# A change to a kernel

A Trainium2 kernel in raw Bass. Each change is traced through the code before it is run; then its result is given, and at the end why.

## The inputs

The reference program's inputs, by name, type and shape:

~~~text
x: float32 [3125, 64]
src: int32 [100000]
dst: int32 [100000]
edge_attr_32: float32 [100000, 32]
edge_attr_64: float32 [100000, 64]
L0_gnn_W1: float32 [5, 64, 128]
L0_gnn_b1: float32 [5, 128]
L0_gnn_W2: float32 [5, 128, 64]
L0_gnn_b2: float32 [5, 64]
L0_gnn_We1: float32 [5, 32, 64]
L0_gnn_be1: float32 [5, 64]
L0_gnn_We2: float32 [5, 64, 64]
L0_gnn_be2: float32 [5, 64]
L0_gnn_res_w: float32 [5]
L0_gnn_dot_scale: float32 [5]
L0_gnn_ln_g: float32 [5, 64]
L0_gnn_ln_b: float32 [5, 64]
L1_gnn_weight: float32 [64, 64]
L1_gnn_bias: float32 [64]
L2_gnn_l1_wq: float32 [64, 128]
L2_gnn_l1_bq: float32 [128]
L2_gnn_l1_wk: float32 [64, 128]
L2_gnn_l1_bk: float32 [128]
L2_gnn_l1_wv: float32 [64, 128]
L2_gnn_l1_bv: float32 [128]
L2_gnn_l1_ws: float32 [64, 64]
L2_gnn_l1_bs: float32 [64]
L2_gnn_l2_wq: float32 [64, 128]
L2_gnn_l2_bq: float32 [128]
L2_gnn_l2_wk: float32 [64, 128]
L2_gnn_l2_bk: float32 [128]
L2_gnn_l2_wv: float32 [64, 128]
L2_gnn_l2_bv: float32 [128]
L2_gnn_l2_ws: float32 [64, 64]
L2_gnn_l2_bs: float32 [64]
~~~

## The kernel

This version passes the check below. Parts that the changes do not touch are left out, as marked.

~~~python
from contextlib import ExitStack
import concourse.bass as bass
from concourse import mybir
ALU = mybir.AluOpType
ACT = mybir.ActivationFunctionType
F32 = mybir.dt.float32
BF16 = mybir.dt.bfloat16
I32 = mybir.dt.int32
U32 = mybir.dt.uint32
U16 = mybir.dt.uint16
U8 = mybir.dt.uint8
F8 = mybir.dt.float8e4
AX_X = mybir.AxisListType.X
P = 128
N = 3125
D = 64
E = 100000
DA = 32
LAYERS = 5
# ... lines 20 to 23 left out
EP = 125
ET = E // EP
GT = 8
QUAD = 4
# ... lines 28 to 33 left out
IDS = D + LAYERS * D
ROW = IDS + 2
# ... lines 36 to 42 left out
JB = 4
IB = ET // JB
CC = 20
NCHUNK = IB // CC
CS = 8
SR = 4
QT = IB // CS
QN = JB * QT
PL = -(-LAYERS // 2)
KEEPS = 5
# ... lines 53 to 57 left out
G_LAG, S_LAG = 1, 5
# ... lines 59 to 71 left out
class Chain:
    def __init__(self, eng, sem, base=0):
        self.eng, self.sem, self.base, self.n = eng, sem, base, 0
    def __call__(self, ins):
        self.n += 1
        ins.then_inc(self.sem, 1)
        self.eng.wait_ge(self.sem, self.base + self.n)
def graph_kernel(nc, x_in, src_in, dst_in, a32_in, a64_in, w1_in, b1_in, w2_in, b2_in, we1_in, be1_in,
                 we2_in, be2_in, resw_in, dots_in, lng_in, lnb_in, gw_in, gb_in, conv_in, out):
    with ExitStack() as ctx:
        def sb(name, shape, dt=F32):
            return ctx.enter_context(nc.sbuf_tensor(name, shape, dt))
        def sem(name):
            return ctx.enter_context(nc.semaphore(name))
# ... lines 86 to 98 left out
        onesb = sb("onesb", [P, P], BF16)
# ... lines 100 to 114 left out
        step2 = sb("step2", [P, 3])
# ... lines 116 to 118 left out
        ps = ctx.enter_context(nc.psum_tensor("ps", [P, 4096], F32))
        def carver(at=0):
            at = [at]
            def carve(*shape, dt=F32):
# ... lines 123 to 125 left out
                words = -(-n * {F32: 4, I32: 4, U32: 4, BF16: 2, U16: 2, U8: 1}[dt] // 4)
                v = big[:, at[0]:at[0] + words]
                at[0] += words
                assert at[0] <= BIG, (at[0], BIG)
                if dt != F32:
                    v = v.bitcast(dt)
                if len(shape) == 2:
                    v = v.rearrange("p (a b) -> p a b", a=shape[0])
                if len(shape) == 3:
                    v = v.rearrange("p (a b c) -> p a b c", a=shape[0], b=shape[1])
                return v
            carve.at = at
            return carve
        carve = carver()
        valid = carve(TILES, dt=BF16)
        b_base = carve.at[0]
        src_i = carve(ET, dt=I32)
        dst_i = carve(ET, dt=I32)
        tmp_i = carve(ET, dt=I32)
        after = carver(b_base)
        we1 = after(PL, P)
# ... lines 147 to 155 stand in the diff
        key = carve(ET)
        blk = carve(ET)
        cnt = carve(IB, W)
        shared = carve.at[0]
        ohv = [carve(JB * CC, 32, dt=BF16) for _ in range(2)]
        ohw = [carve(JB * CC, W + 1, dt=BF16) for _ in range(2)]
        carve = carver(shared)
        keyb = carve(2, CS * EP)
        blkb = carve(2, CS * EP, dt=BF16)
        lhot = carve(2, CS * EP + 4, dt=BF16)
        tabh = carve(IB + 1, 2, W, dt=BF16)
        keyS = carve(len(KEYS), EP)
        blkS = carve(len(KEYS), EP + 1, dt=BF16)
        stage = carve(SR, CS, ROW)
        attr = carve(SR, CS, DA)
        sidx = carve(SR, CS, dt=U32)
        late = carve.at[0]
        slotf = carve(ET)
        rank = carve(ET)
        first = carve(ET)
        junk = carve(TILES)
        junk2 = carve(CS, 2 * W)
        tmpk = carve(TILES)
        assert carve.at[0] - late >= (IB + 1) * W
# ... lines 180 to 206 left out
        assert 3 * TILES <= 5 * CS * EP
# ... lines 208 to 212 left out
        assert under.at[0] <= cnt_base + IB * W
# ... lines 214 to 227 left out
        assert carve.at[0] <= BIG - TILES // 2
# ... lines 229 to 235 left out
        c_base = carve.at[0]
# ... lines 237 to 249 left out
        assert carve.at[0] <= BIG - TILES // 2
# ... lines 251 to 257 left out
        assert carve.at[0] <= BIG - TILES // 2
# ... lines 259 to 275 left out
        assert carve.at[0] <= BIG - TILES // 2
        def bank(b, n=1):
            return ps[:, b * 512:(b + n) * 512]
        pacc = bank(0, 4)
        pA, pB, pC, pD = bank(4), bank(5), bank(6), bank(7)
# ... lines 281 to 283 left out
        ended = sem("ended")
        const_ready = sem("const_ready")
        p_chain = sem("p_chain")
        v_chain = sem("v_chain")
        x_loaded = sem("x_loaded")
        ids_loaded = sem("ids_loaded")
        tail_zeroed = sem("tail_zeroed")
        keys_ready = sem("keys_ready")
        key_turned = sem("key_turned")
        key_kept = sem("key_kept")
        key_stored = sem("key_stored")
        hots_made = sem("hots_made")
        counted = sem("counted")
        count_kept = sem("count_kept")
        sum_made = sem("sum_made")
        crossed = sem("crossed")
        key_loaded = [sem(f"key_loaded{r}") for r in range(2)]
        lhot_made = sem("lhot_made")
        looked = sem("looked")
        ranked = sem("ranked")
        slot_ready = sem("slot_ready")
# ... lines 305 to 312 stand in the diff
        e_biased = sem("e_biased")
        e_act = sem("e_act")
        e_down = sem("e_down")
        e_kept = sem("e_kept")
        stage_ready = sem("stage_ready")
        rows_sent = [sem(f"rows_sent{r}") for r in range(SR)]
        acc_ready = sem("acc_ready")
        acc_summed = sem("acc_summed")
        acc_read = sem("acc_read")
        row_loaded = [sem(f"row_loaded{r}") for r in range(RING)]
        row_pooled = [sem(f"row_pooled{r}") for r in range(RING)]
        cmat_zeroed = sem("cmat_zeroed")
        ids_masked = sem("ids_masked")
        hots_ready = sem("hots_ready")
        half_done = sem("half_done")
        dst_stored = [sem(f"dst_stored{r}") for r in range(2)]
        ohs_kept = sem("ohs_kept")
        dq_kept = sem("dq_kept")
        unpacked_stored = [sem(f"unpacked_stored{r}") for r in range(2)]
        c_added = [sem(f"c_added{m}") for m in range(GT)]
        total_made = sem("total_made")
# ... lines 334 to 404 left out
        def barrier(eng, name):
            eng.drain().then_inc(ended, 1)
            eng.wait_ge(ended, 5 * (PHASES.index(name) + 1))
        PE, DVE, SP = mybir.EngineType.PE, mybir.EngineType.DVE, mybir.EngineType.SP
# ... lines 409 to 419 left out
        def row_of(v, w):
            return v.rearrange("(o f) -> o f", o=1).to_broadcast([P, w])
        def over(v, n):
            return v.unsqueeze(2).to_broadcast([v.shape[0], v.shape[1], n])
        def each(v, n):
            return v.unsqueeze(1).to_broadcast([v.shape[0], n, v.shape[1]])
# ... lines 426 to 451 left out
        def past(i, k):
            return not isinstance(i, int) or i >= k
        def chunk(t, j, k):
            return t + (j + k) // JB, (j + k) % JB
# ... lines 456 to 463 left out
        def load_ids(eng, v, r, lo, hi, landed):
            for j in range(lo, hi):
                eng.dma_start(rowst[:, r, j, :], rows[bass.ds(v[r * (hi - lo) + j - lo], P), IDS:ROW]).then_inc(landed[r], 16)
        def halves(v, top):
            return [y.with_bounds(min_val=0, max_val=top) for x in v for y in (x & 0xFFFF, x >> 16)]
        def blocks(engine, at):
            _, v = nc.values_load_multi_w_load_instructions(
                pairs[0:1, :, :].rearrange("o a b -> o (a b)")[0:1, bass.ds(at * (GT // 2), GT)], engines=(engine,),
# ... lines 472 to 479 left out
        def bucket_of(engine, at):
            _, v = nc.values_load_multi_w_load_instructions(
                bucket[0:1, bass.ds(at * (GT // 2), GT)], engines=(engine,), min_val=0,
                max_val=((W * W - 1) << 16) + W * W - 1, skip_runtime_bounds_check_because=CLAMPED)
            return halves(v, W * W - 1)
        @block.sync
        def _(sp):
            sp.dma_start(src_i[0:EP, :], src_in.rearrange("(p t) -> p t", p=EP)).then_inc(ids_loaded, 16)
            sp.dma_start(dst_i[0:EP, :], dst_in.rearrange("(p t) -> p t", p=EP)).then_inc(ids_loaded, 16)
            a64_v = a64_in.rearrange("(p t) f -> p t f", p=EP)
            a32_v = a32_in.rearrange("(p t) f -> p t f", p=EP)
            def load_stage(t, j):
                tiles = bass.ds(j * IB + t * CS, CS)
                sp.dma_start(stage[0:EP, j, :, 0:D], a64_v[:, tiles, :]).then_inc(stage_loaded[j], 16)
                sp.dma_start(attr[0:EP, j, :, :], a32_v[:, tiles, :]).then_inc(stage_loaded[j], 16)
            for j in range(JB):
                load_stage(0, j)
            sp.wait_ge(const_ready, 1)
            sp.dma_start(rows[E:ROWS, :], zrow[0:P, :]).then_inc(tail_zeroed, 16)
            sp.wait_ge(keys_ready, 1)
            flat1 = we1.rearrange("p a b -> p (a b)")
            for c in range(4):
                sp.dma_start(flat1[c * DA:(c + 1) * DA, 0:LAYERS * D].rearrange("p (l f) -> p l f", l=LAYERS),
                             we1_in.rearrange("l a b -> a l b")).then_inc(edge_weights, 16)
            for l in range(LAYERS):
# ... lines 505 to 511 stand in the diff
                sp.dma_start(blkT[a:b, :], blkS[0:b - a, k, 0:EP]).then_inc(key_stored, 16)
            sp.wait_ge(key_stored, 32 * len(KEYS))
            sp.wait_ge(counted, NCHUNK)
            keyT_v = keyT.rearrange("(q c) p -> q (c p)", c=CS)
            blkT_v = blkT.rearrange("(q c) p -> q (c p)", c=CS)
            def load_keys(t, j):
                r = j % 2
                own = bass.ds(j * QT + t, 1)
                sp.dma_start(keyb[0:EP, r, :], keyT_v[own, :].to_broadcast([EP, CS * EP])).then_inc(key_loaded[r], 16)
                sp.dma_start(blkb[:, r, :], blkT_v[own, :].to_broadcast([P, CS * EP])).then_inc(key_loaded[r], 16)
            load_keys(0, 0)
            load_keys(0, 1)
            def feed(t, j):
                i = t * JB + j
                if not past(i, QN - 2):
                    sp.wait_ge(ranked, i + 1)
                    hold(sp)
                    load_keys(*chunk(t, j, 2))
                if past(i, 1) and not past(i, QN - 3):
                    sp.wait_ge(rows_sent[(j - 1) % JB], (t + (j - 1) // JB) * (16 * CS) + 16 * CS)
                    hold(sp)
                    load_stage(*chunk(t, j, 3))
            def feed_more(t, j):
# ... lines 535 to 537 left out
                load_keys(*chunk(t, j, 2))
                sp.wait_ge(rows_sent[(j - 1) % JB], (t + (j - 1) // JB) * (16 * CS) + 16 * CS)
                hold(sp)
                load_stage(*chunk(t, j, 3))
            for j in range(JB):
                feed(0, j)
            with sp.Fori(1, QT - 1) as t:
                for j in range(JB):
                    feed_more(t, j)
            for j in range(JB):
                feed(QT - 1, j)
            for j in range(JB):
                sp.wait_ge(rows_sent[j], QT * 16 * CS)
# ... lines 551 to 619 left out
            with sp.Fori(0, LAYERS) as l:
# ... lines 621 to 628 left out
                for k, v in enumerate((resw_in, dots_in)):
                    sp.dma_start(cols[:, 2 + k:3 + k], layer(v).rearrange("(o u) -> o u", u=1).to_broadcast([P, 1])).then_inc(weights, 16)
                for k, v in enumerate((b2_in, lng_in, lnb_in)):
                    sp.dma_start(rowb[:, k, :], layer(v).to_broadcast([P, D])).then_inc(weights, 16)
# ... lines 633 to 660 left out
            load_pass(LAYERS * NG, slice(0, D))
# ... lines 662 to 666 left out
        def _(pool):
            chain = Chain(pool, p_chain)
            pool.memset(zerob[:, :], 0.0)
            pool.memset(onesb[:, :], 1.0)
# ... lines 671 to 687 left out
            pool.drain().then_inc(const_ready, 1)
            with pool.Fori(0, QT) as t:
                for j in range(JB):
# ... lines 691 to 693 left out
                    for c in range(CS):
                        pool.indirect_dma_start(
                            out=rows[:, :], out_offset=bass.IndirectOffsetOnAxis(ap=sidx[0:EP, j, c:c + 1], axis=0),
                            in_=stage[0:EP, j, c, :], in_offset=None).then_inc(rows_sent[j], 16)
# ... lines 698 to 700 left out
            def mask_ids(t, r):
# ... lines 702 to 704 left out
                if past(i, 2):
# ... lines 706 to 708 left out
                pool.tensor_tensor(dstl[:, span], rowst[:, r, :, 1], valid[:, span], ALU.mult)
                for k in range(2):
                    last = pool.tensor_tensor(idm[:, r % 2, k * GT:(k + 1) * GT], rowst[:, r, :, k], valid[:, span], ALU.mult)
# ... lines 712 to 732 left out
            pool.drain().then_inc(const_ready, 1)
# ... lines 734 to 749 left out
                edges(l * NG, bass.ds(l * D + D, D))
            barrier(pool, "L0")
            for name in PHASES[3:]:
                barrier(pool, name)
            edges(LAYERS * NG, slice(0, D))
        @block.scalar
        def _(act):
            for k, (a, b) in enumerate(KEYS):
                act.wait_ge(key_turned, 2 * k + 1)
                act.copy(keyS[0:b - a, k, :], pC[0:b - a, 0:EP]).then_inc(key_kept, 1)
                act.wait_ge(key_turned, 2 * k + 2)
                act.copy(blkS[0:b - a, k, 0:EP], pD[0:b - a, 0:EP]).then_inc(key_kept, 1)
            for s in range(NCHUNK):
                act.wait_ge(counted, s + 1)
                act.copy(cnt[:, s * CC:(s + 1) * CC, :], pAB[s % 2][:, 0:CC * W].rearrange("p (c w) -> p c w", c=CC)).then_inc(count_kept, 1)
            act.wait_ge(edge_weights, 16 * EDGE_DMAS)
            ups = ps[:, 0:2048].rearrange("p (b f) -> p b f", b=4)
            def bias(t, j, p):
                at = (t * JB + j) * 3 + p
                n = P if p < 2 else D
                act.wait_ge(e_up, at + 1)
# ... lines 771 to 787 stand in the diff
                i = t * JB + j
                act.wait_ge(attr_turned, i + 1)
                if past(i, 2):
                    act.wait_ge(e_up, i * 3 - 3)
# ... lines 792 to 813 stand in the diff
                i = t * U + r
                if past(i, 2):
                    act.wait_ge(unpacked_stored[r % 2], t * 32 + 16 * (r // 2))
                for h in range(2):
                    act.wait_ge(half_done, i * 2 + (h + 1))
                    hold(act)
                    for k in range(2):
                        at = h * 2 + k
                        act.activation(ohsT[:, r % 2, at * 512:(at + 1) * 512].bitcast(F8), bank(at), ACT.Copy, saturate=False,
                                       accum_out=dqr[:, r * 4 + at:r * 4 + at + 1]).then_inc(ohs_kept, 1)
                if r == U - 1:
                    act.wait_ge(ohs_kept, i * 4 + 4)
                    act.copy(dq.rearrange("p q k -> p (q k)")[:, bass.ds(t * (4 * U), 4 * U)], dqr).then_inc(dq_kept, 1)
                    act.wait_ge(dq_kept, t + 1)
            def more_ids(t, r, v):
                act.wait_ge(ids_masked, t * U + (r + 1))
                hold(act)
                load_ids(act, v, r, *ACT_SHARE, row_loaded)
            v = starts(SCALAR, 0, *ACT_SHARE)
            for r in range(RING):
                load_ids(act, v, r, *ACT_SHARE, row_loaded)
# ... lines 835 to 855 left out
            def copy_turned(first):
                for k, (a, b) in enumerate(CHUNKS):
                    act.wait_ge(n_turned, first + (k + 1))
                    act.copy(xT[:, a * P:b * P], pT[k % 2][0:D, 0:(b - a) * P]).then_inc(n_copied, 1)
            def table_parts(nth, all_ready):
                act.wait_ge(tab_ready, all_ready)
                act.copy(tabp[0], tab).then_inc(tab_hi, 1)
                act.wait_ge(tab_res, nth + 1)
                act.copy(tabp[1], tres).then_inc(tab_mid, 1)
            def upper(s, base, positive):
                if s.lag(2).live():
# ... lines 867 to 872 left out
                    else:
                        act.copy(parts[:, g.r, 0, :], msg[:, g.r % 2, :]).then_inc(hi_ready, 1)
            def middle(s, base):
                if s.live(3):
                    g = s.lag(3)
                    act.wait_ge(res_ready, base + g.i + 1)
                    act.copy(parts[:, g.r, 1, :], res[:, g.r % 2, :]).then_inc(mid_ready, 1)
# ... lines 880 to 910 left out
            def find_over(w, c):
# ... lines 912 to 914 left out
                span = slice(c * CW, (c + 1) * CW)
                act.activation(over_full[w % 2][:, span], craw[w % RAW][:, span], ACT.Relu, bias=step2[:, 2:3]).then_inc(over_made, 1)
            def log_counts(w, c):
# ... lines 918 to 920 left out
                span = slice(c * CW, (c + 1) * CW)
                act.activation(lnc[w % 2][:, span], cfull[w % 2][:, span], ACT.Ln, scale=2.0, bias=tiny[:, 0:1]).then_inc(ln_made, 1)
            def keep_counts(w, k):
                tau = w * TURNS + k
                if k % 2 == 0:
# ... lines 926 to 929 left out
                    act.copy(ct[:, tau % CTS, 0:n], bank(tau % 4)[:, 0:n]).then_inc(ct_kept_a, 1)
# ... lines 931 to 944 left out
            for n in range(2):
# ... lines 946 to 953 left out
                def exps(w, h):
                    at = n * W + w
                    act.wait_ge(bias_ready, at + 1)
                    act.activation(sm[:, w % 2, h, :], sm[:, w % 2, h, :], ACT.Exp, bias=nbias[:, w % 2, h:h + 1],
                                   accum_out=den[:, w % 2, h:h + 1]).then_inc(exp_made, 1)
                def keep_turned(w, slot):
                    tau = (n * W + w) * SLOTS + slot
                    if tau % 2:
# ... lines 962 to 966 left out
                        act.copy(pt[:, tau % 4, 0:cols_n], bank(4 + tau % 2)[:, 0:cols_n]).then_inc(p_kept_a, 1)
# ... lines 968 to 977 left out
            edge_pass(LAYERS * NG, True, slice(0, D))
            root(LAYERS + 4)
        @block.tensor
        def _(pe):
            pe.wait_ge(const_ready, 1)
            pe.wait_ge(keys_ready, 1)
            for k, (a, b) in enumerate(KEYS):
                for m, (src, to) in enumerate(((key, pC), (blk, pD))):
                    if k:
                        pe.wait_ge(key_kept, 2 * k - 1 + m)
                    pe.transpose(to[0:b - a, 0:EP], src[0:EP, a:b], ident[0:EP, 0:EP]).then_inc(key_turned, 1)
            for s in range(NCHUNK):
                pe.wait_ge(hots_made, s + 1)
                if s >= 2:
                    pe.wait_ge(count_kept, s - 1)
                for j in range(JB):
                    for c in range(CC):
                        last = pe.matmul(pAB[s % 2][32 * j:32 * j + 32, c * W:(c + 1) * W], ohv[s % 2][0:EP, j * CC + c, :],
                                         ohw[s % 2][0:EP, j * CC + c, 0:W], start=True, stop=True)
                last.then_inc(counted, 1)
            pe.wait_ge(sum_made, 1)
            pe.wait_ge(key_kept, 2 * len(KEYS))
            pe.matmul(pC[:, 0:W], sumj, csum, start=True, stop=True)
            pe.matmul(pC[:, 32:32 + W], prej, csum, start=True, stop=True).then_inc(crossed, 1)
# ... lines 1002 to 1008 stand in the diff
                if past(i, 1):
                    pe.wait_ge(attr_kept, i)
                own = attr[0:EP, j, :, :].rearrange("p c f -> p (c f)")
                for k in range(2):
                    last = pe.transpose(bank(7)[:, k * EP:(k + 1) * EP], own[:, k * P:(k + 1) * P], ident[0:EP, 0:EP])
                last.then_inc(attr_turned, 1)
            def look_up(t, j):
                i = t * JB + j
                pe.wait_ge(lhot_made, i + 1)
                if past(i, 1):
                    pe.wait_ge(slot_ready, i)
                for c in range(CS):
                    last = pe.matmul(bank(6)[:, c * 2 * W:(c + 1) * 2 * W], lhot[:, j % 2, c * EP:c * EP + P],
                                     tabh.rearrange("p i k w -> p (i k w)")[:, bass.ds(t * (CS * 2 * W) + c * 2 * W, 2 * W)], start=True, stop=True)
                last.then_inc(looked, 1)
            def edge_up(t, j, p):
                at = (t * JB + j) * 3 + p
                n = P if p < 2 else D
                if past(at, 1):
                    pe.wait_ge(e_biased, at)
                for c in range(4):
                    last = pe.matmul(bank(c)[0:n, 0:2 * EP], we1[c * DA:(c + 1) * DA, p, 0:n], attT[c * DA:(c + 1) * DA, j % 2, :],
                                     start=True, stop=True)
                last.then_inc(e_up, 1)
            def edge_down(t, j, p):
                i = t * JB + j
                n = P if p < 2 else D
                for h in range(2 if p < 2 else 1):
                    m = 2 * p + h
                    if past(i, 1) or m >= 2:
                        pe.wait_ge(e_kept, i * KEEPS + (0, -1, 1, 2, 3)[m])
# ... lines 1040 to 1052 stand in the diff
                look_up(t, j)
                i = t * JB + j
                pe.wait_ge(attr_kept, i + 1)
                edge_up(t, j, 0)
                if past(i, 1):
                    edge_down(*chunk(t, j, -1), 2)
                edge_up(t, j, 1)
                edge_down(t, j, 0)
                edge_up(t, j, 2)
                edge_down(t, j, 1)
            for j in range(JB):
                sort_step(0, j)
            with pe.Fori(1, QT) as t:
                for j in range(JB):
                    sort_step(t, j)
            edge_down(QT - 1, JB - 1, 2)
            pe.wait_ge(acc_ready, 1)
            for k, (src, at) in enumerate(((acc3[1], 0), (acc3[2], 3), (acc3[0], 0), (acc4, 3))):
                if k >= 2:
                    pe.wait_ge(acc_read, k - 1)
                for c in range(3):
                    a, b = c * 512, min((c + 1) * 512, TILES)
                    last = pe.matmul(bank(at + c)[:, 0:b - a], ones, src[:, a:b], start=True, stop=True)
                last.then_inc(acc_summed, 1)
            barrier(pe, "sorted")
            def count_group(t, r):
                i = t * U + r
                for h in range(2):
                    pe.wait_ge(hots_ready, i * 2 + (h + 1))
                    if past(i, 1):
                        pe.wait_ge(ohs_kept, i * 4 + (2 * h - 2))
                        pe.wait_ge(c_added[4 * h + 3], i)
                    for j in range(4):
                        m = 4 * h + j
                        for k in range(2):
                            pe.matmul(bank(2 * h + k)[:, j * P:(j + 1) * P], ohS[:, r % 2, m, k * P:(k + 1) * P], identb[:, :], start=True, stop=True)
                        last = pe.matmul(bank(4 + 2 * h + j // 2)[:, j % 2 * 2 * P:(j % 2 + 1) * 2 * P], ohD[:, r % 2, m, :], ohS[:, r % 2, m, :], start=True, stop=True)
# ... lines 1090 to 1097 left out
            pe.matmul(bank(0)[:, 0:W], onesf, degin[:, :], start=True, stop=True).then_inc(total_made, 1)
# ... lines 1099 to 1107 left out
            def open_sums():
                for b in range(4):
                    pe.matmul(bank(b), zerob[:, :], zerob[:, 0:1].to_broadcast([P, 512]), start=True, stop=False, skip_group_check=True)
# ... lines 1111 to 1116 left out
            def gather(g, j):
                q = j // QUAD
                for k in range(2):
                    at = ((q * 2 + k) * QUAD + j % QUAD) * P
                    for c in range(3):
                        last = pe.matmul(pG[g.r][:, j * D:(j + 1) * D], ohsR[:, g.r, at:at + P].bitcast(F8),
# ... lines 1123 to 1129 left out
            def scatter(g, j, w):
                for c in range(3):
                    last = pe.matmul(pacc[:, bass.ds(w[j], D)], hot[:, g.r, j * P:(j + 1) * P], parts[:, g.r, c, j * D:(j + 1) * D],
                                     start=False, stop=False, skip_group_check=True)
                return last
            def turn_over(s, w, base, nth):
                to, of = s.lag(S_LAG), s.lag(G_LAG)
                if s.live(S_LAG):
                    scatter_ready(to, base, nth)
                if s.live(G_LAG):
                    gather_ready(of, base, nth)
                for j in range(GT):
                    if s.live(G_LAG):
                        got = gather(of, j)
                    if s.live(S_LAG):
                        put = scatter(to, j, w)
                if s.live(G_LAG):
                    got.then_inc(gathered, 1)
                if s.live(S_LAG):
                    put.then_inc(scattered, 1)
            with pe.Fori(0, LAYERS) as l:
# ... lines 1151 to 1178 left out
                pe.drain().then_inc(summed, 1)
            barrier(pe, "L0")
            def plain_pass(base, nth):
# ... lines 1182 to 1187 left out
                pe.drain().then_inc(summed, 1)
# ... lines 1189 to 1205 left out
            def turn_counts(w, k):
# ... lines 1207 to 1211 left out
                for a, v in enumerate(range(4 * k, min(4 * k + 4, W))):
                    last = pe.transpose(bank(tau % 4)[:, a * P:(a + 1) * P], cfull[w % 2][:, v * P:(v + 1) * P], ident[:, :])
                last.then_inc(ct_turned, 1)
            def sum_rows(w, k):
# ... lines 1216 to 1219 left out
                for a, v in enumerate(range(4 * k, min(4 * k + 4, W))):
                    last = pe.matmul(bank(4 + w % 2)[:, 0:D], ct[:, tau % CTS, a * P:(a + 1) * P], hsrc[:, v, :], start=(v == 0), stop=(v == W - 1))
                last.then_inc(ct_used, 1)
                if k == TURNS - 1:
                    pe.nop(nofuse=True)
                    pe.drain().then_inc(row_summed, 1)
# ... lines 1226 to 1233 left out
            for n in range(2):
# ... lines 1235 to 1247 left out
                def scores(w, c, h):
# ... lines 1249 to 1252 left out
                    pe.matmul(bank(sigma % 4)[:, 0:b - a], qT[h * D:(h + 1) * D, w * P:(w + 1) * P], kT[h * D:(h + 1) * D, a:b],
                              start=True, stop=True).then_inc(s_made, 1)
                def turn_p(w, slot):
# ... lines 1256 to 1260 left out
                    for i, v in enumerate(range(4 * b, min(4 * b + 4, W))):
                        last = pe.transpose(bank(4 + tau % 2)[:, i * P:(i + 1) * P], sm[:, w % 2, h, v * P:(v + 1) * P], ident[:, :])
                    last.then_inc(p_turned, 1)
                def weigh(w, slot):
# ... lines 1265 to 1270 left out
                    for i, v in enumerate(range(4 * b, min(4 * b + 4, W))):
                        last = pe.matmul(bank(6 + h)[:, 0:D], pt[:, tau % 4, i * P:(i + 1) * P], vN[:, v, h * D:(h + 1) * D],
                                         start=(v == 0), stop=(v == W - 1))
                    last.then_inc(pt_used, 1)
                    if b == len(SC) - 1:
                        pe.drain().then_inc(o_made, 1)
# ... lines 1277 to 1292 left out
        def _(dve):
            chain = Chain(dve, v_chain)
# ... lines 1295 to 1302 left out
            dve.scalar_tensor_tensor(key[0:EP, :], kv[0:EP, :], 32.0, kw[0:EP, :], ALU.mult, ALU.add)
# ... lines 1304 to 1306 left out
            dve.drain().then_inc(keys_ready, 1)
            kv_v = kv.rearrange("p (j i) -> p j i", j=JB)
            kw_v = kw.rearrange("p (j i) -> p j i", j=JB)
            for s in range(NCHUNK):
                if s >= 2:
                    dve.wait_ge(counted, s - 1)
                for j in range(JB):
                    cut = slice(s * CC, (s + 1) * CC)
                    dve.tensor_tensor(ohv[s % 2][0:EP, j * CC:(j + 1) * CC, :], each(fjv[0:EP, 1, 0:32], CC),
                                      over(kv_v[0:EP, j, cut], 32), ALU.is_equal)
                    last = dve.tensor_tensor(ohw[s % 2][0:EP, j * CC:(j + 1) * CC, 0:W], each(wid[0:EP, 0:W], CC),
# ... lines 1318 to 1325 left out
            chain(dve.tensor_tensor(prej, prej, sumj, ALU.mult))
            chain(dve.tensor_scalar(vtri, fjv[:, 1, :], pjv[:, 1:2], pjv[:, 2:3], ALU.is_gt, ALU.mult))
            for k in range(2):
                dve.tensor_scalar(step2[:, k:k + 1], iotap[:, :], k + 1.0, -1.0, ALU.is_ge, ALU.mult)
            dve.memset(tiny[:, :], TINY)
            dve.memset(step2[:, 2:3], 1.0 - FULL)
            dve.wait_ge(count_kept, NCHUNK)
            chain(dve.tensor_reduce(csum, cnt.rearrange("p i w -> p w i"), AX_X, ALU.add))
            dve.drain().then_inc(sum_made, 1)
# ... lines 1335 to 1340 left out
            for k in range(2):
                chain(dve.tensor_tensor_scan(cum[:, k, :], nn[:, k, :], zrow[:, 0:W], 0.0, ALU.add, ALU.add))
            more, whole = init[:, 0:1], nn_i[:, 0:1]
            chain(dve.tensor_scalar(more, cum[:, 1, W - 1:W], float(QUAD - 1), None, ALU.add))
            chain(dve.tensor_copy(whole, more))
            chain(dve.tensor_scalar(whole, whole, QUAD.bit_length() - 1, None, ALU.logical_shift_right))
            chain(dve.tensor_scalar(whole, whole, QUAD.bit_length() - 1, None, ALU.logical_shift_left))
            chain(dve.tensor_copy(more, whole))
            chain(dve.tensor_tensor(more, more, cum[:, 1, W - 1:W], ALU.subtract))
            chain(dve.tensor_tensor(nn[:, 1, W - 1:W], nn[:, 1, W - 1:W], more, ALU.add))
            chain(dve.tensor_tensor(cum[:, 1, W - 1:W], cum[:, 1, W - 1:W], more, ALU.add))
            dve.drain().then_inc(sum_made, 1)
            dve.wait_ge(crossed, 2)
            for k in range(2):
                chain(dve.tensor_tensor(exc[:, k, :], cum[:, k, :], nn[:, k, :], ALU.subtract))
                chain(dve.tensor_scalar(exc[:, k, :], exc[:, k, :], pD[:, k:k + 1], None, ALU.add))
            chain(dve.tensor_tensor(init, exc[:, 0, :], pC[:, 32:32 + W], ALU.add))
            dve.tensor_copy(tabT[:, 0, :], init)
            for w in range(W):
                last = dve.tensor_tensor_scan(tabT[:, 1:IB + 1, w], cnt[:, :, w], zrow[:, 0:IB], init[:, w:w + 1], ALU.add, ALU.add)
            chain(last)
# ... lines 1362 to 1378 stand in the diff
                n = P if p < 2 else D
                dve.wait_ge(e_biased, at + 1)
                if past(at, 2):
# ... lines 1382 to 1387 stand in the diff
                base = j * IB + t * CS
                dve.wait_ge(key_loaded[r], t * 64 + (j // 2 * 32 + 32))
                if past(i, 2):
                    dve.wait_ge(looked, i - 1)
                dve.tensor_scalar(lhot[:, r, 0:CS * EP], blkb[:, r, :], iotap[:, 0:1], None, ALU.is_equal).then_inc(lhot_made, 1)
                if past(i, 1):
                    dve.wait_ge(slot_chain, i)
                for c in range(CS):
                    last = dve.scalar_tensor_tensor(junk[0:EP, c * EP:(c + 1) * EP], keyb[0:EP, r, c * EP:(c + 1) * EP], key[0:EP, bass.ds(base + c, 1)],
# ... lines 1397 to 1417 stand in the diff
            chain(dve.tensor_tensor(e28[:, 0, 0:W], exc[:, 1, :], nn[:, 1, :], ALU.add))
            chain(dve.scalar_tensor_tensor(e28[:, 1, 0:W], nn[:, 1, :], float(P), nn[:, 0, :], ALU.mult, ALU.subtract))
            chain(dve.tensor_copy(e28[:, 2, 0:W], exc[:, 1, :]))
            chain(dve.tensor_copy(e28[:, 3, 0:W], nn[:, 0, :]))
            for j in range(JB):
                last = dve.tensor_copy(e7[32 * j:32 * j + 32, :, :],
                                       e28[32 * j:32 * j + 32, :, :].rearrange("p k (a j) -> p k a j", j=JB)[:, :, :, j])
            chain(last)
            for k in range(3):
                last = dve.memset(acc3[k], 0.0)
            chain(last)
            for a in range(W7):
                chain(dve.scalar_tensor_tensor(acc3[0], gio, e7[:, 0, a:a + 1], acc3[0], ALU.is_ge, ALU.add))
                for k in (1, 2):
                    chain(dve.tensor_scalar(tmpk, gio, e7[:, 2 * (k - 1), a:a + 1], e7[:, 2 * k - 1, a:a + 1], ALU.is_ge, ALU.mult))
                    chain(dve.tensor_tensor(acc3[k], acc3[k], tmpk, ALU.add))
            chain(dve.tensor_scalar(acc4, gio, e7[:, 0, W7 - 1:W7], None, ALU.is_ge))
            chain(dve.tensor_scalar(tmpk, gio, float(P), None, ALU.mult))
            dve.drain().then_inc(acc_ready, 1)
            sums0, sums3 = ps[:, 0:TILES], ps[:, 3 * 512:3 * 512 + TILES]
            dve.wait_ge(acc_summed, 1)
            chain(dve.tensor_tensor(oft, tmpk, sums0, ALU.subtract))
            dve.drain().then_inc(acc_read, 1)
            chain(dve.tensor_scalar(oft, oft, float(E), None, ALU.min))
            tiles = oft[0:1, :].rearrange("o (g k) -> o g k", k=GT)
            for lo, hi in (SP_SHARE, POOL_SHARE, ACT_SHARE):
                last = dve.tensor_copy(offs[0:1, lo * NG:hi * NG].rearrange("o (g k) -> o g k", k=hi - lo), tiles[:, :, lo:hi])
# ... lines 1445 to 1447 left out
            dve.drain().then_inc(acc_read, 1)
# ... lines 1449 to 1451 left out
            chain(dve.scalar_tensor_tensor(oft, tmpk, -float(W), sums0, ALU.mult, ALU.add))
# ... lines 1453 to 1458 left out
            chain(dve.tensor_scalar(tmpk[0:1, :], tmpk[0:1, :], 2.0, None, ALU.mult))
            chain(dve.scalar_tensor_tensor(tmpk[0:1, :], oft[0:1, :], float(W), tmpk[0:1, :], ALU.mult, ALU.add))
            chain(dve.tensor_copy(kc_i, tmpk[0:1, :]))
            chain(dve.tensor_scalar(vtab[0:1, :], kv_i.rearrange("o (q k) -> o q k", k=QUAD)[:, :, 0], 6 * D, None, ALU.mult))
            def two_in_one(to, of, shift):
                of = of.rearrange("o (a b) -> o a b", b=2)
                chain(dve.tensor_scalar(to, of[:, :, 0], shift, None, ALU.logical_shift_left))
                chain(dve.tensor_scalar(of[:, :, 1], of[:, :, 1], shift + 16, None, ALU.logical_shift_left))
                chain(dve.tensor_tensor(to, to, of[:, :, 1], ALU.bitwise_or))
# ... lines 1468 to 1475 left out
            def one_hots(t, r, m):
                i = t * U + r
                if m == 0:
                    dve.wait_ge(ids_masked, i + 1)
                    if past(i, 2):
                        dve.wait_ge(half_done, i * 2 - 2)
                    if past(i, 2):
# ... lines 1483 to 1488 left out
            def count_tiles(t, r):
# ... lines 1490 to 1493 left out
                for m in range(GT):
# ... lines 1495 to 1497 left out
                    if past(i, 1) or m:
                        dve.wait_ge(c_added[(m - 1) % GT], i + (1 if m else 0))
                    dve.tensor_tensor(own, own, bank(4 + m // 2)[:, m % 2 * 2 * P:(m % 2 + 1) * 2 * P], ALU.add).then_inc(c_added[m], 1)
                    if not past(i, NG - 1) or not isinstance(i, int):
                        one_hots(*chunk(t, r, 1), m)
# ... lines 1503 to 1513 left out
            dve.drain().then_inc(cmat_ready, 1)
            chain(dve.tensor_reduce(degin[:, 0:ROWSUMS], cmat[:, 0:ROWSUMS * NP].rearrange("p (w f) -> p w f", w=ROWSUMS), AX_X, ALU.add))
            dve.wait_ge(rows_counted, W - ROWSUMS)
            dve.drain().then_inc(deg_ready, 1)
            dve.wait_ge(dq_kept, TRIPS)
            for v in range(W):
                chain(dve.scalar_tensor_tensor(dqj, vq[:, :], float(v // 2), dq[:, :, v % 2], ALU.is_equal, ALU.mult, accum_out=deg[:, 0, v:v + 1]))
            dve.wait_ge(total_made, 1)
            chain(dve.tensor_reduce(total[:, 0:1], bank(0)[:, 0:W], AX_X, ALU.add))
            chain(dve.tensor_scalar(excess[:, 0:1], total[:, 0:1], -1.0, float(E), ALU.mult, ALU.add))
            chain(dve.tensor_scalar(total, degin[:, :], FULL, excess[:, 0:1], ALU.is_ge, ALU.mult))
            chain(dve.tensor_tensor(deg[:, 1, :], degin[:, :], total, ALU.add))
            chain(dve.tensor_scalar(deg[:, :, :], deg[:, :, :], 1.0, None, ALU.max))
            dve.drain().then_inc(deg_ready, 1)
# ... lines 1528 to 1533 left out
            def norm(ch, to, affine, nth):
                ch(dve.tensor_reduce(st[:, 0, :], t1, AX_X, ALU.add))
                ch(dve.tensor_scalar(st[:, 1, :], st[:, 0, :], 1.0 / D, None, ALU.mult))
                ch(dve.tensor_tensor(t1, t1, over(st[:, 1, :], D), ALU.subtract))
                ch(dve.tensor_tensor(t2, t1, t1, ALU.mult))
                ch(dve.tensor_reduce(st[:, 2, :], t2, AX_X, ALU.add))
                dve.tensor_scalar(st[:, 3, :], st[:, 2, :], 1.0 / D, LN_EPS, ALU.mult, ALU.add).then_inc(var_ready, 1)
                dve.wait_ge(root_ready, nth)
                ch(dve.reciprocal(st[:, 5, :], st[:, 4, :]))
                ch(dve.tensor_tensor(to, t1, over(st[:, 5, :], D), ALU.mult))
                if affine:
                    ch(dve.tensor_tensor(to, to, each(rowb[:, 1, :], W), ALU.mult))
                    ch(dve.tensor_tensor(to, to, each(rowb[:, 2, :], W), ALU.add))
# ... lines 1547 to 1553 left out
            def remake(s, base):
                if s.live(2):
# ... lines 1556 to 1559 left out
                    dve.tensor_tensor(hot[:, g.r, KEEP * P:].rearrange("p (a b) -> p a b", a=MADE), each(iota1b[:, 0:P], MADE),
# ... lines 1561 to 1573 left out
            def message(s, base, kind, nth):
                if s.live(2):
# ... lines 1576 to 1579 left out
                    got = pG[g.r][:, :]
                    if kind == "edge":
                        dve.wait_ge(edge_loaded[g.r], (nth * TRIPS + g.t) * HARD + HARD)
                        dve.wait_ge(edge_pooled[g.r], (nth * TRIPS + g.t) * SOFT + SOFT)
                        dve.tensor_tensor(msg[:, g.r % 2, :], got, edge[:, g.r, :, :].rearrange("p c f -> p (c f)"), ALU.mult).then_inc(m_ready, 1)
                    else:
                        dve.wait_ge(edge_loaded[g.r], (nth * TRIPS + g.t) * HARD + HARD)
                        dve.wait_ge(edge_pooled[g.r], (nth * TRIPS + g.t) * SOFT + SOFT)
                        dve.tensor_tensor(msg[:, g.r % 2, :], got, edge[:, g.r, :, :].rearrange("p c f -> p (c f)"), ALU.add).then_inc(m_ready, 1)
# ... lines 1589 to 1604 left out
            dve.drain().then_inc(x_ready, 1)
            dve.drain().then_inc(w_free, 1)
            END = 11
            with dve.Fori(0, LAYERS) as l:
                dve.wait_ge(weights, l * (16 * WEIGHT_DMAS) + 16 * WEIGHT_DMAS)
                def node_act(k):
# ... lines 1611 to 1614 left out
                    dve.scalar_tensor_tensor(hidn[:, k % 2, 0:n], hbn[:, k % 2, 0:n], 0.1, hbn[:, k % 2, 0:n], ALU.mult, ALU.max).then_inc(n_act, 1)
                node_act(0)
                for k, (a, b) in enumerate(CHUNKS):
# ... lines 1618 to 1620 left out
                    dve.tensor_tensor(tab[:, a:b, :], pAB[k % 2][:, 0:(b - a) * D].rearrange("p (w f) -> p w f", w=b - a),
                                      each(rowb[:, 0, :], b - a), ALU.add).then_inc(tab_ready, 1)
# ... lines 1623 to 1630 left out
                lc = Chain(dve, l_chain, l * END)
                lc(dve.tensor_tensor(scale[:, :], cols[:, 2:3], cols[:, 3:4], ALU.mult))
                dve.wait_ge(summed, l + 1)
                lc(dve.scalar_tensor_tensor(flat(t1), sums, scale[:, 0:1], flat(x), ALU.mult, ALU.add))
# ... lines 1635 to 1637 left out
                dve.drain().then_inc(x_ready, 1)
                dve.drain().then_inc(w_free, 1)
# ... lines 1640 to 1650 left out
            chain(dve.tensor_tensor(t2, x, over(deg[:, 0, :], D), ALU.mult))
            dve.drain().then_inc(x_ready, 1)
# ... lines 1653 to 1655 left out
            def add_over(w, c):
# ... lines 1657 to 1660 left out
                span = slice(c * CW, (c + 1) * CW)
                dve.scalar_tensor_tensor(cfull[w % 2][:, span], over_full[w % 2][:, span], excess[:, 0:1], craw[w % RAW][:, span], ALU.mult, ALU.add).then_inc(cfull_made, 1)
            def keep_counts(w, k):
                tau = w * TURNS + k
                if k % 2:
# ... lines 1666 to 1669 left out
                    dve.tensor_copy(ct[:, tau % CTS, 0:n], bank(tau % 4)[:, 0:n]).then_inc(ct_kept_v, 1)
            def make_mask(w, c):
                dve.wait_ge(ln_made, w * CUTS + c + 1)
                span = slice(c * CW, (c + 1) * CW)
                dve.scalar_tensor_tensor(lnc[w % 2][:, span], lnc[w % 2][:, span], STEEP, lnc[w % 2][:, span], ALU.mult, ALU.min).then_inc(mask_done, 1)
            def take_row(w):
                dve.wait_ge(row_summed, w + 1)
                dve.tensor_scalar(t1[:, w, :], bank(4 + w % 2)[:, 0:D], deg[:, 1, w:w + 1], None, ALU.mult).then_inc(row_taken, 1)
# ... lines 1678 to 1692 left out
            chain(dve.tensor_tensor(t1, t1, each(rowb[:, 0, :], W), ALU.add))
# ... lines 1694 to 1696 left out
            for n in range(2):
# ... lines 1698 to 1706 left out
                dve.drain().then_inc(qkv_ready, 1)
                def take_scores(w, c, h):
# ... lines 1709 to 1715 left out
                    dve.tensor_tensor_reduce(out=sm[:, w % 2, h, a:b], in0=bank(sigma % 4)[:, 0:b - a], in1=mask[w % 2][:, a:b],
                                             scale=1.0, scalar=FAR, op0=ALU.add, op1=ALU.max,
                                             accum_out=smx[:, w % 2, h, c:c + 1]).then_inc(s_taken, 1)
                def take_max(w):
# ... lines 1720 to 1722 left out
                    dve.tensor_scalar(nbias[:, w % 2, :], mxg[:, w % 2, :], -1e20, -1.0, ALU.max, ALU.mult).then_inc(bias_ready, 1)
                def keep_turned(w, slot):
                    tau = (n * W + w) * SLOTS + slot
                    if tau % 2 == 0:
# ... lines 1727 to 1731 left out
                        dve.tensor_copy(pt[:, tau % 4, 0:cols_n], bank(4 + tau % 2)[:, 0:cols_n]).then_inc(p_kept_v, 1)
                yc = Chain(dve, o_chain, n * W * 4)
                def join(w, h):
                    omega = (n * W + w) * 2 + h
                    if h == 0:
# ... lines 1737 to 1739 left out
                        yc(dve.tensor_scalar(rden[:, w % 2, :], rden[:, w % 2, :], 1.0 / HEADS, None, ALU.mult))
                    dve.wait_ge(o_made, omega + 1)
                    if h == 0:
                        yc(dve.scalar_tensor_tensor(yt, bank(6)[:, 0:D], rden[:, w % 2, 0:1], skip[:, w, :], ALU.mult, ALU.add))
                        dve.drain().then_inc(o_used, 1)
                    else:
                        dve.scalar_tensor_tensor(x0[:, w, :], bank(7)[:, 0:D], rden[:, w % 2, 1:2], yt, ALU.mult, ALU.add).then_inc(o_used, 1)
# ... lines 1747 to 1766 left out
            dve.drain().then_inc(tab_ready, 1)
# ... lines 1768 to 1773 left out
            dve.drain().then_inc(final_ready, 1)
# ... lines 1775 to 1793 left out
~~~

## The check

Each version is built for the chip and then run in the instruction-level simulator with its race detector on. The run must end, and the outputs must be finite and agree with the reference within bounds. A version can fail by a data race, a semaphore race, a deadlock, NaN or inf, wrong values, a read of memory that it has not written, or a refusal by the build. The simulator fills memory that was never written with NaN and refuses most reads of bytes that still belong to an earlier tile. The race detector takes semaphore waits and drains, with what follows from them, as order. Queue order serves between TensorE's matmuls and transposes, except in the row-tile case below; on another engine it does not order a compute instruction's write after an earlier compute instruction's read, whatever the distance. It also counts as data races, when nothing orders them, two engines on one PSUM bank and 32-partition quadrant, reads included; two matmuls from different row tiles of one tiling mode into one bank and quadrant; and two Pool instructions in which different Q7 cores both read or both write the same 16 partitions, the cores being counted from each operand's start partition. A wait on an engine's compute instruction covers its earlier compute instructions. Most reads of SBUF or PSUM bytes last written under another tensor's name are refused, padding included.

## Change 1, to the kernel above

~~~diff
--- before.py
+++ after.py
@@ -147,9 +147,6 @@
         we2 = after(PL, P)
         be1 = after(PL)
         be2r = after(LAYERS * D)
-        be2h = after(LAYERS * D, dt=BF16)
-        be2v = after(LAYERS * D)
-        be2p = after(PL, 4 * P, dt=BF16)
         ids = carve(ET, 2)
         kv = carve(ET)
         kw = carve(ET)
@@ -305,8 +302,6 @@
         slot_chain = sem("slot_chain")
         stage_loaded = [sem(f"stage_loaded{r}") for r in range(SR)]
         edge_weights = sem("edge_weights")
-        be2_chain = sem("be2_chain")
-        be2_ready = sem("be2_ready")
         attr_turned = sem("attr_turned")
         attr_kept = sem("attr_kept")
         e_up = sem("e_up")
@@ -505,7 +500,7 @@
                 half = slice((l % 2) * D, (l % 2 + 1) * D)
                 sp.dma_start(we2[half, l // 2, half], we2_in[l]).then_inc(edge_weights, 16)
                 sp.dma_start(be1[half, l // 2:l // 2 + 1], be1_in[l].rearrange("(a u) -> a u", u=1)).then_inc(edge_weights, 16)
-            sp.dma_start(be2r[0:3, :], be2_in.rearrange("(o l) f -> o (l f)", o=1).to_broadcast([3, LAYERS * D])).then_inc(edge_weights, 16)
+            sp.dma_start(be2r, be2_in.rearrange("(o l) f -> o (l f)", o=1).to_broadcast([P, LAYERS * D])).then_inc(edge_weights, 16)
             for k, (a, b) in enumerate(KEYS):
                 sp.wait_ge(key_kept, 2 * k + 2)
                 sp.dma_start(keyT[a:b, :], keyS[0:b - a, k, :]).then_inc(key_stored, 16)
@@ -771,17 +766,10 @@
                 if past(at, 2):
                     act.wait_ge(e_act, at - 1)
                 act.activation(hb[0:n, (j + p) % 2, :, :], ups[0:n, :, 0:2 * EP], ACT.Identity, bias=be1[0:n, p:p + 1]).then_inc(e_biased, 1)
-            def keep_edges(t, j, m):
-                act.wait_ge(e_down, (t * JB + j) * KEEPS + m + 1)
-                got = bank(4 + m % 2)[0:EP, :]
-                if m < 4:
-                    to = stage[0:EP, j, 4 * (m % 2):4 * (m % 2) + 4, D + (m // 2) * P:D + (m // 2 + 1) * P]
-                    act.copy(to, got.rearrange("p (a f) -> p a f", a=4)).then_inc(e_kept, 1)
-                else:
-                    act.copy(stage[0:EP, j, :, D + 2 * P:IDS], got.rearrange("p (a f) -> p a f", a=CS)).then_inc(e_kept, 1)
             def stage_ids(t, j):
                 tiles = bass.ds(j * IB + t * CS, CS)
                 act.wait_ge(slot_ready, t * JB + (j + 1))
+                act.wait_ge(e_kept, (t * JB + j) * KEEPS + KEEPS)
                 act.copy(sidx[0:EP, j, :], slotf[0:EP, tiles])
                 act.copy(stage[0:EP, j, :, IDS:ROW], ids[0:EP, tiles, :]).then_inc(stage_ready, 1)
             def fill(t, j):
@@ -792,22 +780,16 @@
                 act.copy(attT[:, j % 2, :], bank(7)[:, 0:2 * EP]).then_inc(attr_kept, 1)
                 bias(t, j, 0)
                 if past(i, 1):
-                    keep_edges(*chunk(t, j, -1), 4)
                     stage_ids(*chunk(t, j, -1))
                 if past(i, JB):
                     act.wait_ge(rows_sent[j], t * (16 * CS))
                 bias(t, j, 1)
-                keep_edges(t, j, 0)
-                keep_edges(t, j, 1)
                 bias(t, j, 2)
-                keep_edges(t, j, 2)
-                keep_edges(t, j, 3)
             for j in range(JB):
                 fill(0, j)
             with act.Fori(1, QT) as t:
                 for j in range(JB):
                     fill(t, j)
-            keep_edges(QT - 1, JB - 1, 4)
             stage_ids(QT - 1, JB - 1)
             barrier(act, "sorted")
             def keep(t, r):
@@ -1002,7 +984,7 @@
             pe.wait_ge(sum_made, 2)
             pe.matmul(pD[:, 0:2], vtri, cum[:, :, W - 1], start=True, stop=True).then_inc(crossed, 1)
             pe.wait_ge(edge_weights, 16 * EDGE_DMAS)
-            pe.wait_ge(be2_ready, 1)
+            pe.wait_ge(sum_made, 3)
             def turn_attr(t, j):
                 i = t * JB + j
                 pe.wait_ge(stage_loaded[j], t * 32 + 32)
@@ -1040,13 +1022,12 @@
                     to = bank(4 + h)[0:EP, :]
                     for _ in range(12 if m == j == 0 else 1):
                         pe.matmul(bank(4 + h), zerob[:, :], each(iota1b[:, 0:P], 4), start=True, stop=True)
-                    pe.matmul(to, onesb[:, 0:EP], be2p[:, p, :], start=True, stop=False, skip_group_check=True)
                     if h == 0:
                         pe.wait_ge(e_act, i * 3 + p + 1)
                     tiles = [(h, c) for c in range(4)] if p < 2 else [(k, c) for k in range(2) for c in range(4)]
                     for a, (k, c) in enumerate(tiles):
                         last = pe.matmul(to[:, a * n:(a + 1) * n], hid[0:n, (j + p) % 2, c, k * EP:(k + 1) * EP], we2[0:n, p, 0:n],
-                                         start=False, stop=True, skip_group_check=True)
+                                         start=True, stop=True)
                     last.then_inc(e_down, 1)
             def sort_step(t, j):
                 turn_attr(t, j)
@@ -1362,17 +1343,8 @@
             chain(dve.tensor_copy(tabh[:, :, 0, :], tabT))
             chain(dve.tensor_tensor(tabh[:, :, 1, :], tabT, tabh[:, :, 0, :], ALU.subtract))
             chain(dve.memset(lhot[:, :, CS * EP:], 0.0))
+            dve.drain().then_inc(sum_made, 1)
             dve.wait_ge(edge_weights, 16 * EDGE_DMAS)
-            bc = Chain(dve, be2_chain)
-            bc(dve.tensor_copy(be2h[0:3, :], be2r[0:3, :]))
-            bc(dve.scalar_tensor_tensor(be2v[0:3, :], be2h[0:3, :], step2[0:3, 0:1], be2r[0:3, :], ALU.mult, ALU.add))
-            bc(dve.tensor_copy(be2h[0:3, :], be2v[0:3, :]))
-            bc(dve.scalar_tensor_tensor(be2r[0:3, :], be2h[0:3, :], step2[0:3, 1:2], be2v[0:3, :], ALU.mult, ALU.add))
-            bc(dve.memset(be2p[:, :, :], 0.0))
-            for p in range(PL):
-                n = P if p < 2 else D
-                last = dve.tensor_copy(be2p[0:3, p, :].rearrange("p (a f) -> p a f", f=n), each(be2r[0:3, p * P:p * P + n], 4 * P // n))
-            last.then_inc(be2_ready, 1)
             def leaky(t, j, p):
                 i = t * JB + j
                 at = i * 3 + p
@@ -1382,6 +1354,16 @@
                     dve.wait_ge(e_down, i * KEEPS + (-1, 0, 2)[p])
                 k = (j + p) % 2
                 dve.scalar_tensor_tensor(hid[0:n, k, :, :], hb[0:n, k, :, :], 0.1, hb[0:n, k, :, :], ALU.mult, ALU.max).then_inc(e_act, 1)
+            def keep_edges(t, j, m):
+                i = t * JB + j
+                dve.wait_ge(e_down, i * KEEPS + m + 1)
+                if m == 0 and past(i, JB):
+                    dve.wait_ge(rows_sent[j], t * (16 * CS))
+                n, a = (P, 4) if m < 4 else (D, CS)
+                tiles = slice(4 * (m % 2), 4 * (m % 2) + 4) if m < 4 else slice(0, CS)
+                at = m // 2 * P
+                dve.tensor_tensor(stage[0:EP, j, tiles, D + at:D + at + n], bank(4 + m % 2)[0:EP, :].rearrange("p (a f) -> p a f", a=a),
+                                  each(be2r[0:EP, at:at + n], a), ALU.add).then_inc(e_kept, 1)
             def find_slots(t, j):
                 i = t * JB + j
                 r = j % 2
@@ -1397,21 +1379,28 @@
                                                     tri[0:EP, 0:EP], ALU.is_equal, ALU.mult, accum_out=rank[0:EP, bass.ds(base + c, 1)])
                 last.then_inc(ranked, 1)
                 leaky(t, j, 0)
+                if past(i, 1):
+                    keep_edges(*chunk(t, j, -1), 4)
                 dve.wait_ge(looked, i + 1)
                 for c in range(CS):
                     last = dve.scalar_tensor_tensor(junk2[0:EP, c, :], wid[0:EP, :], kw[0:EP, bass.ds(base + c, 1)],
                                                     bank(6)[0:EP, c * 2 * W:(c + 1) * 2 * W], ALU.is_equal, ALU.mult, accum_out=first[0:EP, bass.ds(base + c, 1)])
                 last.then_inc(slot_chain, 1)
                 leaky(t, j, 1)
+                keep_edges(t, j, 0)
+                keep_edges(t, j, 1)
                 dve.wait_ge(slot_chain, i + 1)
                 tiles = bass.ds(base, CS)
                 dve.tensor_tensor(slotf[0:EP, tiles], rank[0:EP, tiles], first[0:EP, tiles], ALU.add).then_inc(slot_ready, 1)
                 leaky(t, j, 2)
+                keep_edges(t, j, 2)
+                keep_edges(t, j, 3)
             for j in range(JB):
                 find_slots(0, j)
             with dve.Fori(1, QT) as t:
                 for j in range(JB):
                     find_slots(t, j)
+            keep_edges(QT - 1, JB - 1, 4)
             dve.wait_ge(e_kept, QN * KEEPS)
             chain(dve.memset(e28[:, :, :], 0.0))
             chain(dve.memset(e28[:, 0, :], 1e9))
~~~

### Trace

1. Hunks, in order.
 - Carving: `be2h`, `be2v`, `be2p` leave the `after` region; `be2r` keeps its 320 words.
 - Semaphores: `be2_chain`, `be2_ready` removed.
 - SP: the `be2r` DMA fills 128 partitions instead of 3.
 - ACT: `keep_edges` removed; `stage_ids` gains a wait on `e_kept`.
 - PE start: `be2_ready` 1 becomes `sum_made` 3.
 - PE `edge_down`: bias matmul removed; tile matmuls become start=True, on banks 4 and 5.
 - DVE: bias split removed; a drain raises `sum_made`; `keep_edges` added (bank 4/5 plus `be2r` into `stage`, raising `e_kept`), called five times per step.

2. Space and overlay. `after` starts at `b_base`, over `src_i`, `dst_i`, `tmp_i` (3 x 800 = 2400 words). we1 384 + we2 384 + be1 3 + be2r 320 = 1091 words, so `be2r` is at words 771 to 1091, crossing from `src_i` into `dst_i`. Does the wider DMA hit live ids on partitions 3 to 124? SP issues it after `sp.wait_ge(keys_ready, 1)`, behind DVE's drain. The DVE lines making `ids` are left out, but the drain covers every DVE reader. The region above 2400 (`ids`, `kv`) is untouched.

3. `be2r` first read. `keep_edges` reads `be2r[0:EP, at:at+n]`, written by the DMA on all 128 partitions under `big`. DMA count: 4 + 2*5 + 1 = 15, unchanged by the hunk, so `16 * EDGE_DMAS` still means all. DVE keeps `dve.wait_ge(edge_weights, 16 * EDGE_DMAS)` before `find_slots`. The full count means landed data. Written before read.

4. Start of PE. `sum_made`: drain 1, drain 2, new drain 3, all on DVE. PE waits 1, 2, then 3. Between 2 and 3 DVE waits `crossed` 2, which PE raises before its wait on 3, so no cycle. `be2_ready` also protected DVE's reads of pD and pC (banks 7 and 6) from `turn_attr` and `look_up`; both reads are chained before the third drain. Banks 4 and 5 (counting, read by ACT) are settled by `count_kept` NCHUNK behind `sum_made` 1.

5. Accumulation flags. For m=0, the zero matmul writes all 512 columns, start and stop; then four matmuls write columns 0-128, ..., 384-512, each start=True. Does a later start destroy earlier slices? The Trainium skill's PSUM page states that `first_mm` clears bits, not data, and overwrites its own elements; no slice receives a second addend. m=4 has eight slices of 64, all 512 columns. Rows 0 to 124 are read as `[0:EP]`. For p=2, K is 64 from partition 0, beside a K=128 zero matmul in the same bank: these are not two different row tiles of one tiling mode. Nothing lost.

6. Values. m=0,1: at=0, n=128, a=4, tiles 0:4 and 4:8. m=2,3: at=128. m=4: at=256, n=64, a=8, columns D+256 = 320 to 384 = IDS. `be2r` is laid out as (l f), so 256:320 is layer 4, and 0:128 layers 0 and 1, matching `we2[half, l // 2, half]`. The bias is added once per element. Shapes agree: out [125,4,128], PSUM [125,4,128], `each` [125,4,128]; for m=4 [125,8,64].

7. Operand legality. The DVE add has one PSUM input, one SBUF input and an fp32 SBUF output, starting at partition 0. The PSUM page allows one PSUM tensor input. Legal.

8. Bank handshakes. `edge_down` waits `e_kept` at 5i+(0,-1,1,2,3)[m]. DVE order of increments: m=4 of i-1 (5i), m=0 (5i+1), m=1 (5i+2), m=2 (5i+3), m=3 (5i+4). PE m=0 of i waits 5i, the release of bank 4; m=1 waits 5i-1, the release of bank 5 by m=3 of i-1; m=2 waits 5i+1; m=3 waits 5i+2; m=4 waits 5i+3. Each wait precedes even the zero matmul. `e_kept` has one incrementing engine, in order. No bank collision.

9. Could DVE now stall PE in a circle? Step i=0: DVE raises `lhot_made` 1 and `ranked` 1, then leaky 0 waits `e_biased` 1 (PE transpose, look-up, up 0; ACT bias 0). No m=4. `looked` 1 is already given. leaky 1 waits `e_biased` 2: up 1 and bias 1 need nothing later. Keep 0 waits `e_down` 1: PE needs `e_act` 1, given. Keep 1 likewise. leaky 2 waits `e_biased` 3 and `e_down` 2. Keep 2 and 3 wait 3 and 4: `e_kept` 1, 2 and `e_act` 2 were given.
 Step i=5 (t=1, j=1): leaky 0 waits `e_biased` 16 and `e_down` 24; PE's `look_up` needs `slot_ready` 5, from step 4. Keep 4 of step 4 waits `e_down` 25; PE `edge_down(prev, 2)` needs `e_kept` 23 and `e_act` 15, both from step 4. ACT `stage_ids(prev)` waits `slot_ready` 5 and `e_kept` 25, the latter raised before leaky 1 blocks on ACT's bias 1. Placing keep 4 ahead of leaky 1 is what breaks the possible cycle. Keep 0 waits `e_down` 26, needing `e_kept` 25 and `e_act` 16.
 Last: DVE keep 4 of step 99 waits `e_down` 500, PE's trailing `edge_down(QT - 1, JB - 1, 2)`, needing `e_kept` 498 and `e_act` 300. ACT then passes 500.

10. `stage` reuse. At (t, j) with i >= 4, DVE waits `rows_sent[j]` for t*128, and each round gives 8 x 16 = 128. At i=5 that is 128 on slot 1, sent after `stage_ready` for step 1. No increment for the next round can mix in, since ACT must first see this step's `e_kept`. Keeps 1 to 4 follow that wait on DVE. The columns D:IDS are disjoint from SP's 0:D and ACT's IDS:ROW.

11. Does Pool see DVE's writes? ACT waits `e_kept` for 5(i+1), then raises `stage_ready`. Pool's wait lines are left out; an order by `stage_ready` now carries the DVE writes transitively. ACT's `sidx` rewrite is still behind its own `rows_sent[j]` wait in the earlier fill.

12. Orders lost with ACT's `e_down` waits. `attT` rests on `e_up` 3i-3, `hb` on `e_act` at-1, banks 0-3 on `e_biased`, `hid` on DVE's `e_down`. None used ACT's removed waits.

13. Is `dve.wait_ge(e_kept, QN * KEEPS)`, now a self-wait, weaker? It used to prove ACT past everything but its last `stage_ids`. DVE leaky 2 of step 99 waits `e_biased` 300, which covers `stage_ids` of step 98 and the last biases; `e_down` 500 covers PE's last reads. Only the last `stage_ids` stays outside, exactly the set outside before; DVE's reuse lies in other bytes as far as the printed carving shows. Equivalent.

14. Does `stage` alias the counting one-hots? Those take 2560 + 2 x 1040 = 4640 words from `shared` with W = 25; keyb 2000 + blkb 1000 + lhot 1004 + tabh 5025 already pass that. No overlap.

15. Weighing. No fault stands. The riskiest new access is DVE's write of `stage` at slot reuse, closed by `dve.wait_ge(rows_sent[j], t * (16 * CS))`; next is the crossed waiting of ACT and DVE around m=4, closed by keep 4 standing before leaky 1. The remaining doubt lies in the omitted Pool waits and aliases. The forecast is a pass.

Verdict before the run: it passes the check (chance of passing: 90 in 100).

### Result

The version passed the check. It also gave the right result on a Trainium2 chip.

## Why change 1 passed

A near version failed with a data race:

~~~text
PsumBankConflict: PSUM bank conflict (core 0): DVE READ(ps) and the earlier PE WRITE(ps) both use PSUM bank 7, partitions 0-31, and nothing orders them: the earlier instruction is PE instruction #819 and engine DVE is only synchronized with PE instructions through #817.
Prior Instruction I-7447 :  PE Matmult out=[dt.float32@ps_set+3709:[[4096, 128], [1, 125]]] in=[dt.float32@ident_set:[[128, 125], [1, 125]], dt.float32@big_set+35601:[[46976, 125], [1, 128]]] start_tensor_calc=True stop_tensor_calc=True is_transpose=True tile_size=(128, 128) tile_position=(0, 0)  update:S[attr_turned]++1
[cut]
~~~

From that version to this one:

~~~diff
--- before.py
+++ after.py
@@ -985,4 +985,5 @@
             pe.matmul(pD[:, 0:2], vtri, cum[:, :, W - 1], start=True, stop=True).then_inc(crossed, 1)
             pe.wait_ge(edge_weights, 16 * EDGE_DMAS)
+            pe.wait_ge(sum_made, 3)
             def turn_attr(t, j):
                 i = t * JB + j
@@ -1343,4 +1344,5 @@
             chain(dve.tensor_tensor(tabh[:, :, 1, :], tabT, tabh[:, :, 0, :], ALU.subtract))
             chain(dve.memset(lhot[:, :, CS * EP:], 0.0))
+            dve.drain().then_inc(sum_made, 1)
             dve.wait_ge(edge_weights, 16 * EDGE_DMAS)
             def leaky(t, j, p):
~~~

The easiest place to break is the start of the edge loop. The old `pe.wait_ge(be2_ready, 1)` guarded the bias data. It also held PE until DVE had finished with `pC` and `pD`. `pD` is `bank(7)`, which `turn_attr` fills with its first transposes, and DVE reads it after `dve.wait_ge(crossed, 2)` in `chain(dve.tensor_scalar(exc[:, k, :], exc[:, k, :], pD[:, k:k + 1], None, ALU.add))`. Once the bias split is gone, `pe.wait_ge(sum_made, 3)` must take over that order. Its increment comes from `dve.drain().then_inc(sum_made, 1)`, after both `pD` reads and the `pC` read.

The near version lacks exactly that wait and drain. Its message names a PE transpose that updates `attr_turned` and writes at `ps` column 3709, which is 3584 + 125: the k = 1 half in bank 7. The other side is a DVE read of `ps` in bank 7, not printed as an instruction; it is likely the `pD[:, k:k + 1]` operand. The wait on `edge_weights` orders PE after DMAs, but not after DVE's reads of `pD`.

The deciding rule is in the check and the message: two engines on one PSUM bank and quadrant need an order. The Trainium skill's PSUM page makes this a hardware error too, reads included.

The trace in hindsight. The forecast was right. Step 4 decided it: it saw that `be2_ready` also covered DVE's reads of `pD` and `pC`, and that the third drain follows them. The pass settles the doubts about circular waiting in step 9 and `stage` reuse in step 10 for this build. Step 11 rested on Pool's left-out wait lines, step 2 partly on the left-out lines that make `ids`, step 13 on aliases partly left out, and step 14 on a W of 25 whose definition is left out. Step 15 ranked `stage` and the m=4 order as riskiest, while the near run shows the bank 7 handover also needed its own wait.

To carry over. When a change deletes a producer together with the semaphore wait that announced it, list every earlier read of PSUM banks on the signalling engine that this wait also ordered, and check that a remaining wait still covers them before the other engine writes those banks.
